# A change to a kernel

A Trainium2 kernel in raw Bass. Each change is traced through the code before it is run; then its result is given, and at the end why.

## The inputs

The reference program's inputs, by name, type and shape:

~~~text
dense_ctx: float32 [512, 16]
ids: int32 [512, 64]
tbl_0: float32 [1000, 16]
tbl_1: float32 [1250, 16]
tbl_2: float32 [125000, 16]
tbl_3: float32 [1000, 16]
tbl_4: float32 [12500, 16]
tbl_5: float32 [125000, 16]
tbl_6: float32 [1250, 16]
tbl_7: float32 [125000, 16]
tbl_8: float32 [125000, 16]
tbl_9: float32 [125000, 16]
tbl_10: float32 [12500, 16]
tbl_11: float32 [1000, 16]
tbl_12: float32 [125000, 16]
tbl_13: float32 [125000, 16]
tbl_14: float32 [125000, 16]
tbl_15: float32 [1000, 16]
tbl_16: float32 [12500, 16]
tbl_17: float32 [125000, 16]
tbl_18: float32 [1250, 16]
tbl_19: float32 [1250, 16]
tbl_20: float32 [1250, 16]
tbl_21: float32 [125000, 16]
tbl_22: float32 [1000, 16]
tbl_23: float32 [125000, 16]
tbl_24: float32 [125000, 16]
tbl_25: float32 [1250, 16]
tbl_26: float32 [125000, 16]
tbl_27: float32 [1250, 16]
tbl_28: float32 [1250, 16]
tbl_29: float32 [12500, 16]
tbl_30: float32 [12500, 16]
tbl_31: float32 [12500, 16]
tbl_32: float32 [12500, 16]
tbl_33: float32 [125000, 16]
tbl_34: float32 [12500, 16]
tbl_35: float32 [12500, 16]
tbl_36: float32 [1000, 16]
tbl_37: float32 [1250, 16]
tbl_38: float32 [1000, 16]
tbl_39: float32 [12500, 16]
tbl_40: float32 [1000, 16]
tbl_41: float32 [1250, 16]
tbl_42: float32 [1250, 16]
tbl_43: float32 [1000, 16]
tbl_44: float32 [1250, 16]
tbl_45: float32 [1250, 16]
tbl_46: float32 [12500, 16]
tbl_47: float32 [12500, 16]
tbl_48: float32 [1250, 16]
tbl_49: float32 [1000, 16]
tbl_50: float32 [1000, 16]
tbl_51: float32 [12500, 16]
tbl_52: float32 [12500, 16]
tbl_53: float32 [1000, 16]
tbl_54: float32 [1000, 16]
tbl_55: float32 [1000, 16]
tbl_56: float32 [1000, 16]
tbl_57: float32 [1250, 16]
tbl_58: float32 [1000, 16]
tbl_59: float32 [1000, 16]
tbl_60: float32 [1250, 16]
tbl_61: float32 [1250, 16]
tbl_62: float32 [1250, 16]
tbl_63: float32 [1250, 16]
W_top1: float32 [400, 512]
b_top1: float32 [512]
W_top2: float32 [512, 256]
b_top2: float32 [256]
W_top3: float32 [256, 1]
L0_rec_W0: float32 [128, 4096]
L0_rec_b0: float32 [128]
L0_rec_W1: float32 [128, 8192]
L0_rec_b1: float32 [128]
L0_rec_W2: float32 [128, 8192]
L0_rec_b2: float32 [128]
~~~

## The kernel

This version passes the check below. Parts that the changes do not touch are left out, as marked.

~~~python
from contextlib import ExitStack
import numpy as np
import concourse.bass as bass
from concourse import mybir
F32 = mybir.dt.float32
F32R = mybir.dt.float32r
I32 = mybir.dt.int32
ALU = mybir.AluOpType
ACT = mybir.ActivationFunctionType
AX = mybir.AxisListType
P = 128
BATCH, FIELDS, EMBED, HID, DENSE = 512, 64, 16, 128, 16
COLS = 512
CHUNK_B = COLS // EMBED
CHUNKS = BATCH // CHUNK_B
HALF_B = CHUNK_B // 2
SHIFTS = 8
PAIR_SHIFTS = 4
QUAD = 4
GROUP_B = P // EMBED
BLOCKS = CHUNK_B // GROUP_B
HALF_ROWS = P // 2
TILE_B = HALF_ROWS // EMBED
HALVES, BANK_BLOCKS = 2, BLOCKS // 2
GRAM_BANKS = 2
# ... lines 26 to 28 left out
GROUPS = 1 + L2_GROUPS
ALL_GROUPS = CHUNKS * GROUPS
SPLIT_UNITS = 3
L1_SPLIT = 2 * QUAD
L2_SPLIT = L2_GROUPS * SPLIT_UNITS * QUAD
SPLIT_TILES = L1_SPLIT + L2_SPLIT
L1_PLAIN, L2_PLAIN = 2 * QUAD, L2_GROUPS * QUAD
FLOAT_SLOTS, UNIT_SLOTS = 2, 3
HALVES_SLOT = UNIT_SLOTS
L1_PAIR = {1: 0, 0: 1, 2: 2, 3: 3}
COPIES = PAIR_SHIFTS + SHIFTS
LAND_SLOTS = 3
LANDED = 2 * 16
W2_PART = 16
F_BLOCK = 8
HALF_BLOCKS = FIELDS // F_BLOCK
GRAM_BLOCKS = 2 * HALF_BLOCKS
PLAIN_BLOCKS = W2_PART // F_BLOCK
TOP1, TOP2 = 512, 256
PIECE = COLS // HID
L1_PIECES, SPLIT_PIECES = L1_SPLIT // PIECE, SPLIT_TILES // PIECE
PLAIN_PIECES = (slice(0, COLS), slice(COLS, 2 * COLS), slice(2 * COLS, (L1_PLAIN + 1) * HID))
def piece(weights, k):
    return weights[:, k * PIECE:(k + 1) * PIECE, :].rearrange("p t o -> p (t o)")
def is_plain(k):
    return k % HALF_BLOCKS < PLAIN_BLOCKS
def splits_before(k):
    return sum(not is_plain(n) for n in range(k))
class Chunk:
    def __init__(self, n, r):
        self.n, self.r = n, r
        self.par = r % 2
    def plus(self, k):
        return Chunk(self.n, self.r + k)
    def is_(self, number):
        return isinstance(self.n, int) and 2 * self.n + self.r == number
    def count(self, per_chunk, more=0):
        if isinstance(self.n, int):
            return per_chunk * (2 * self.n + self.r) + more
        return self.n * (2 * per_chunk) + (per_chunk * self.r + more)
    def turn(self, per_turn, more=0):
        if isinstance(self.n, int):
            return per_turn * (self.n + self.r // 2) + more
        return self.n * per_turn + (per_turn * (self.r // 2) + more)
class Group:
    def __init__(self, chunk, j, k=None):
        self.chunk, self.j, self.k = chunk, j, k
        self.is_first = chunk.is_(0) and j == -1
        self.has_layer1 = not chunk.is_(CHUNKS - 1)
        self.is_layer1 = self.layer1_at(0)
    def count(self, per_group, more=0):
        return self.chunk.count(GROUPS * per_group, per_group * (1 + self.j) + more)
    def layer1_at(self, back):
        j = self.j - back
        return j in (-1, 0) if self.chunk.is_(0) else self.has_layer1 and j == 2
    def before(self):
        if self.chunk.is_(0):
            return 1 + self.j, min(1 + self.j, 2)
        return 1 + self.j, 1 + (self.has_layer1 and self.j > 2)
    def units(self, more=0):
        groups, layer1 = self.before()
        return self.chunk.count(2 * GROUPS - 1, 2 * groups - layer1 + more)
    def unit_slot(self, pos):
        groups, layer1 = self.before()
        return (2 * groups - layer1 + pos // 3) % UNIT_SLOTS
    def float_slot(self, pos):
        groups, layer1 = self.before()
        return (groups + layer1 + pos // 3) % FLOAT_SLOTS
    def unit_freed(self, pos):
        past = [(0, 1)] if pos == 3 else []
        for back in range(1, 4):
            past += [(back, 1)] if self.layer1_at(back) else [(back, 3), (back, 1)]
        back, at = past[UNIT_SLOTS - 1]
        return self.freed(back, at)
    def float_freed(self, pos):
        past = [(0, 0)] if pos == 3 else []
        for back in range(1, 4):
            past += [(back, 3), (back, 0)] if self.layer1_at(back) else [(back, 0)]
        back, at = past[FLOAT_SLOTS - 1]
        return self.freed(back, at)
    def freed(self, back, at):
        if self.chunk.is_(0) and self.j - back < -1:
            return None
        return self.count(QUAD, at + 1 - QUAD * back)
    def copies(self, more=0):
        return self.chunk.count(COPIES, PAIR_SHIFTS + self.k + more)
    def land_slot(self, n):
        return (PAIR_SHIFTS + self.k + n) % LAND_SLOTS
    def landed(self, n):
        return self.chunk.count(LANDED * COPIES // LAND_SLOTS, LANDED * ((PAIR_SHIFTS + self.k + n) // LAND_SLOTS + 1))
def layer1_group(c):
    if c.is_(0):
        return Group(c, -1, -PAIR_SHIFTS)
    if c.is_(1):
        return Group(c.plus(-1), 0, 0)
    return Group(c.plus(-1), 2, 4)
def layer2_group(c, i):
    if c.is_(0):
        return Group(c, i + 1, PAIR_SHIFTS + 2 * i)
    if i < 2 or c.is_(CHUNKS - 1):
        return Group(c, i, 2 * i)
    return Group(c, i + 1, PAIR_SHIFTS + 2 * i)
def build(nc, ids, field_info, tables, dense, w0a, w0b, w0a_split, w0b_split, w1, w1_split, w2, bias, wt1, wt1d, bt1, wt2, bt2, wt3, ident, mask, out):
    x0_scratch = nc.dram_tensor("x0_scratch", (CHUNKS, X0_ROWS, COLS), F32, kind="Internal").ap()
    x1_scratch = nc.dram_tensor("x1_scratch", (CHUNKS, X1_ROWS, COLS), F32, kind="Internal").ap()
    gram_scratch = nc.dram_tensor("gram_scratch", (HID, HALF_BLOCKS, 2 * CHUNKS, F_BLOCK * HALF_B), F32, kind="Internal").ap()
    with ExitStack() as ctx:
        def sb(name, shape, dt=F32):
            return ctx.enter_context(nc.sbuf_tensor(name, shape, dt))
        def ps(name, shape):
            return ctx.enter_context(nc.psum_tensor(name, shape, F32))
        def sem(name):
            return ctx.enter_context(nc.semaphore(name))
        def sb_twice(name, other, shape):
            with nc.sbuf_tensor(other, shape, F32) as whole:
                pass
            return ctx.enter_context(nc.sbuf_tensor(name, shape, F32R)), whole
# ... lines 146 to 152 left out
        w_hi = sb("w_hi", [P, SPLIT_TILES, HID], F32R)
        w_lo, w_whole = sb_twice("w_lo", "w_whole", [P, SPLIT_TILES, HID])
# ... lines 155 to 159 left out
        emb = sb("emb", [P, 2, HALF_B * EMBED])
        x0_shift = sb("x0_shift", [P, 2, SHIFTS, COLS])
        land = sb("land", [P, LAND_SLOTS, COLS])
# ... lines 163 to 165 left out
        z_sq = sb("z_sq", [FIELDS, COLS])
        x1 = sb("x1", [P, COLS])
        x2 = sb("x2", [P, COLS])
        x2t = sb("x2t", [P, COLS])
# ... lines 170 to 172 left out
        work = gram[:, :, :].rearrange("p f b -> p (f b)")
# ... lines 174 to 183 left out
        def gram_view(b):
            return b.rearrange("p q (h n) -> p (q h) n", h=CHUNKS // QUAD).rearrange("p c (f b) -> p c f b", f=F_BLOCK)
        gram_buffers = [gram_view(b) for b in (z_float[:, 0], z_float[:, 1], z[:, HALVES_SLOT], x0_shift[:, 1, 0:QUAD], x0_shift[:, 1, QUAD:])]
        GRAM_BUFFERS = len(gram_buffers)
        gram_hi, gram_lo = ([gram_view(b[:, slot]) for slot in range(UNIT_SLOTS)] for b in (z_hi, z_lo))
        GRAM_SLOTS = len(gram_hi)
# ... lines 190 to 193 left out
        operand = [ps("operand_even", [P, COLS]), ps("operand_odd", [P, COLS])]
        z_ps = ps("z_ps", [P, 2, COLS])
        turn_gram_ps = ps("turn_gram_ps", [P, COLS])
        x0t_ps = ps("x0t_ps", [P, 2 * BLOCKS, FIELDS])
        gram_banks = [turn_gram_ps[:, :], x0t_ps[:, :, :].rearrange("p b f -> p (b f)")]
        def stage_of(k):
            return stage[k if k < L1_PIECES else (k - L1_PIECES) % len(stage)]
        stage = [z_ps[:, 0, :], z_ps[:, 1, :], acc2[:, :], turn_gram_ps[:, :],
                 x0t_ps[:, :, :].rearrange("p b f -> p (b f)")]
        ids_in, const_in, w0_in, w1_in, w1_split_in, top_in = (sem(s) for s in ("ids_in", "const_in", "w0_in", "w1_in", "w1_split_in", "top_in"))
        wt2_in = sem("wt2_in")
        w2_in = [sem(f"w2_in_{k}") for k in range(FIELDS // W2_PART)]
        w2_rounded, w2_split = sem("w2_rounded"), sem("w2_split")
        gram_rounded, gram_split = sem("gram_rounded"), sem("gram_split")
        w_rounded, w_split = sem("w_rounded"), sem("w_split")
        w0_staged = sem("w0_staged")
        rows_step, rows_ready, rows_free, rows_copied, gather_begun = (
            sem(s) for s in ("rows_step", "rows_ready", "rows_free", "rows_copied", "gather_begun"))
        w0_summed = sem("w0_summed")
        gathered = [sem("gathered_even"), sem("gathered_odd")]
        x0_stored = [sem("x0_stored_even"), sem("x0_stored_odd")]
        x0_loaded = [sem("x0_loaded_even"), sem("x0_loaded_odd")]
        x0_rest_loaded = [sem("x0_rest_loaded_even"), sem("x0_rest_loaded_odd")]
        x1_stored, gram_stored = sem("x1_stored"), sem("gram_stored")
        landed = [sem(f"landed_{s}") for s in range(LAND_SLOTS)]
        copied, squared = sem("copied"), sem("squared")
        formed = sem("formed")
        halves_formed = sem("halves_formed")
# ... lines 222 to 237 left out
        def _(sp):
            def at(*offsets):
                return [x if isinstance(x, int) else sp.compute_val(x) for x in offsets]
            def wait_all(*waits):
                for s, value in [(s, at(value)[0]) for s, value in waits]:
                    sp.wait_ge(s, value)
                sp.sem_inc(sp_passed, 1)
            sp.dma_start(ids_sb, ids).then_inc(ids_in, 16)
            sp.dma_start(info_sb[:, :], field_info).then_inc(ids_in, 16)
            sp.dma_start(w_whole[:, 0:L1_SPLIT, :], w0a_split).then_inc(w0_in, 16)
            sp.dma_start(w0b_split_stage, w0b_split).then_inc(w0_in, 16)
            sp.dma_start(w0_sb[:, :, :], w0a).then_inc(w0_in, 16)
            sp.dma_start(w0b_stage, w0b).then_inc(w0_in, 16)
            sp.dma_start(w_whole[:, L1_SPLIT:, :], w1_split).then_inc(w1_split_in, 16)
            for t, s in ((bias_sb, bias), (ident_sb, ident), (mask_sb, mask)):
                sp.dma_start(t[:, :], s).then_inc(const_in, 16)
            sp.dma_start(w1_sb[:, :, :], w1).then_inc(w1_in, 16)
            def store_x0(c):
                offsets = at(*(c.count(X0_ROWS * COLS, s * (COLS // 2)) for s in range(2)))
                wait_all((gathered[c.par], c.turn(16 * HALF_B, 16 * HALF_B)))
                for s in range(2):
                    src = emb[s * FIELDS:(s + 1) * FIELDS, c.par, :].rearrange("p (r n) -> p r n", r=1)
                    dst = bass.AP(x0_scratch.tensor, offsets[s],
                                  [[COLS, FIELDS], [FIELDS * COLS, 3], [1, COLS // 2]])
                    sp.dma_start(dst, src.to_broadcast([FIELDS, 3, COLS // 2])).then_inc(x0_stored[c.par], 16)
            def load_copies(c, first, end, loaded, *waits):
                offset, = at(c.count(X0_ROWS * COLS, first * SHIFTS * COLS))
                wait_all(*waits)
                sp.dma_start(x0_shift[:, c.par, first:end], bass.AP(
                    x0_scratch.tensor, offset,
                    [[COLS, P], [SHIFTS * COLS, end - first], [1, COLS]])).then_inc(loaded[c.par], 16)
            def load_x0(c):
                waits = [(x0_stored[c.par], c.turn(32, 32))]
                if not (c.is_(0) or c.is_(1)):
                    waits.append((halves_formed, Group(c.plus(-2), 4).count(2, 2)))
                load_copies(c, 1, 5, x0_loaded, *waits)
            def load_x0_rest(c):
                load_copies(c, 5, SHIFTS, x0_rest_loaded)
            def load_x0_base(c):
                if c.is_(0) or c.is_(1):
                    load_copies(c, 0, 1, x0_rest_loaded)
                else:
                    load_copies(c, 0, 1, x0_rest_loaded,
                                (x0_turned, c.count(1, -1)))
            def load_pair(c, m):
                g = layer1_group(c)
                offsets = at(*(c.count(X0_ROWS * COLS, (half * (FIELDS + PAIR_SHIFTS) + m) * COLS) for half in range(2)))
                slot = g.land_slot(m)
                waits = []
                if not (c.is_(0) and m < LAND_SLOTS):
                    waits.append((copied, g.copies(m - LAND_SLOTS + 1)))
                if m == LAND_SLOTS:
                    waits.append((squared, c.count(1, 1)))
                wait_all(*waits)
                for half in range(2):
                    sp.dma_start(land[half * FIELDS:(half + 1) * FIELDS, slot, :], bass.AP(
                        x0_scratch.tensor, offsets[half], [[COLS, FIELDS], [1, COLS]])).then_inc(landed[slot], 16)
            def store_x1(c):
                offsets = at(c.count(X1_ROWS * COLS), c.count(X1_ROWS * COLS, HID * COLS))
                wait_all((x1_ready, c.count(1, 1)))
                for offset, n in zip(offsets, (HID, SHIFTS)):
                    sp.dma_start(bass.AP(x1_scratch.tensor, offset, [[COLS, n], [1, COLS]]),
                                 x1[0:n, :]).then_inc(x1_stored, 16)
            def load_shift(c, i):
                g, n = layer2_group(c, i // 2), i % 2
                offset, = at(c.count(X1_ROWS * COLS, i * COLS))
                waits = [(copied, g.copies(n - LAND_SLOTS + 1))]
                if i == 0:
                    waits.append((x1_stored, c.count(32, 32)))
                wait_all(*waits)
                sp.dma_start(land[:, g.land_slot(n), :], bass.AP(
                    x1_scratch.tensor, offset, [[COLS, P], [1, COLS]])).then_inc(landed[g.land_slot(n)], LANDED)
            def store_gram(c, half):
                offset, = at(c.count(2 * F_BLOCK * HALF_B, half * F_BLOCK * HALF_B))
                wait_all((gram_staged, c.count(BLOCKS, 2 * half + 2)))
                sp.dma_start(bass.AP(gram_scratch.tensor, offset,
                                     [[2 * CHUNKS * FIELDS * HALF_B, HID], [2 * CHUNKS * F_BLOCK * HALF_B, HALF_BLOCKS],
                                      [1, F_BLOCK * HALF_B]]),
                             gram[:, :, :].rearrange("p (k f) b -> p k (f b)", f=F_BLOCK)).then_inc(gram_stored, 16)
# ... lines 317 to 335 left out
                    store_x0(c.plus(2))
            c0, c1 = Chunk(0, 0), Chunk(0, 1)
            store_x0(c0)
            sp.wait_ge(x0_stored[0], 32)
            load_pair(c0, 0)
            load_x0(c0)
            load_pair(c0, 1)
            load_pair(c0, 2)
            load_x0_rest(c0)
            load_x0_base(c0)
            load_pair(c0, 3)
            store_x0(c1)
            load_x0(c1)
            for m in range(PAIR_SHIFTS):
                load_pair(c1, m)
            load_x0_rest(c1)
            store_x1(c0)
            load_x0_base(c1)
            for i in range(5):
                load_shift(c0, i)
            store_x1(c1)
# ... lines 357 to 377 left out
            def load_gram(k):
                half, fb = k // HALF_BLOCKS, k % HALF_BLOCKS
                sp.dma_start(gram_buffers[k % GRAM_BUFFERS].rearrange("p c f b -> p (c f b)"), bass.AP(
                    gram_scratch.tensor, (fb * 2 + half) * CHUNKS * F_BLOCK * HALF_B,
                    [[2 * CHUNKS * FIELDS * HALF_B, HID], [1, CHUNKS * F_BLOCK * HALF_B]],
                )).then_inc(gram_loaded[k % GRAM_BUFFERS], 16)
            def reload_gram(k):
                old = k - GRAM_BUFFERS
                if is_plain(old):
                    sp.wait_ge(gram_used, old + 1)
                else:
                    sp.wait_ge(gram_split, splits_before(old) + 1)
                load_gram(k)
            def load_w2(part, groups_used, units_used=0):
                sp.wait_ge(used, Group(end, groups_used).count(4, units_used))
                sp.dma_start(w2_parts[part], w2[:, part * W2_PART:(part + 1) * W2_PART, :]).then_inc(w2_in[part], 16)
# ... lines 394 to 426 left out
            def begin_gathers(c):
                pool.wait_ge(rows_copied, c.count(1, 1))
                pool.sem_inc(gather_begun, 1)
            def gather(c, js):
                for j in js:
                    pool.indirect_dma_start(
                        out=emb[:, c.par, j * EMBED:(j + 1) * EMBED], out_offset=None, in_=tables,
                        in_offset=bass.IndirectOffsetOnAxis(ap=rows_chunk[:, c.par, j:j + 1], axis=0),
                    ).then_inc(gathered[c.par], 16)
            def low_part(g, pos):
                slot = g.unit_slot(pos)
                pool.wait_ge(rounded, g.units((pos + 1) // 2))
                pool.tensor_tensor(z_lo[:, slot], z[:, slot], z_hi[:, slot].bitcast(F32),
                                   ALU.subtract).then_inc(subtracted, 1)
# ... lines 441 to 463 left out
        def _(dve):
            dve.wait_ge(ids_in, 32)
            for part, cols in enumerate((slice(0, 2 * HALF_B), slice(2 * HALF_B, CHUNKS * HALF_B))):
# ... lines 467 to 472 left out
                dve.wait_ge(rows_step, step + 3)
                dve.tensor_scalar(rows[:, cols], ids_tmp[:, cols], info_sb[:, 2:3], None, ALU.add).then_inc(rows_ready, 1)
            w0_flat = w0_sb[:, :, :].rearrange("p t o -> p (t o)")
            for k in range(L1_PIECES):
                dve.wait_ge(w0_staged, k + 1)
                dve.tensor_tensor(stage[k], piece(w_whole, k), stage[k], ALU.add).then_inc(w0_summed, 1)
            for k, cols in enumerate(PLAIN_PIECES):
                bank = stage[L1_PIECES + k][:, 0:cols.stop - cols.start]
                dve.wait_ge(w0_staged, L1_PIECES + k + 1)
                dve.tensor_tensor(w0_flat[:, cols], w0_flat[:, cols], bank, ALU.add).then_inc(w0_summed, 1)
            for k in range(SPLIT_PIECES):
                dve.wait_ge(w_rounded, k + 1)
                dve.tensor_tensor(piece(w_lo, k), stage_of(k), piece(w_hi, k).bitcast(F32),
                                  ALU.subtract).then_inc(w_split, 1)
            dve.wait_ge(const_in, 48)
            dve.tensor_scalar(bias3_sb[:, :], bias_sb[:, 2:3], float(EMBED), None, ALU.mult).then_inc(bias3_ready, 1)
            def times(bank, tiles, x0_tiles):
                return operand[bank][:, :].rearrange("p (q n) -> p q n", q=1).to_broadcast([P, tiles, COLS]), x0_tiles
            def form(g, pos, bank, x0_tiles):
                is_float = pos == 0 or pos == 3 and g.is_layer1
                freed = g.float_freed(pos) if is_float else g.unit_freed(pos)
                if freed is not None:
                    dve.wait_ge(used, freed)
                out = z_float[:, g.float_slot(pos)] if is_float else z[:, g.unit_slot(pos)]
                dve.tensor_tensor(out, *times(bank, QUAD, x0_tiles), ALU.mult).then_inc(formed, 1)
            def form_half(g, half, bank, x0_tiles):
                if not g.is_first or half:
                    dve.wait_ge(halves_split, g.count(2, half))
                dve.tensor_tensor(z_ps[:, :, :], *times(bank, 2, x0_tiles), ALU.mult).then_inc(halves_formed, 1)
            def split_half(g, half):
                dve.wait_ge(halves_rounded, g.count(2, half + 1))
                tiles = slice(2 * half, 2 * half + 2)
                dve.tensor_tensor(z_lo[:, HALVES_SLOT, tiles], z_ps[:, :, :],
                                  z_hi[:, HALVES_SLOT, tiles].bitcast(F32), ALU.subtract).then_inc(halves_split, 1)
            def layer1(c, pos, half=None):
                g, pair = layer1_group(c), L1_PAIR[pos]
                if half != 1:
                    dve.wait_ge(copied, g.copies(pair + 1))
                if pair == 0:
                    dve.wait_ge(x0_loaded[c.par], c.turn(16, 16))
                if half is None:
                    form(g, pos, pair % 2, x0_shift[:, c.par, 1:5])
                else:
                    form_half(g, half, pair % 2, x0_shift[:, c.par, 1 + 2 * half:3 + 2 * half])
            def layer2(c, i, pos, half=None):
                g = layer2_group(c, i)
                if pos in (1, 2) and half != 1:
                    dve.wait_ge(copied, g.copies(pos // 2 + 1))
                if i == 0 and pos == 1:
                    dve.wait_ge(x0_rest_loaded[c.par], c.turn(32, 32))
                tile = QUAD * (pos % 2)
                if half is None:
                    form(g, pos, pos // 2, x0_shift[:, c.par, tile:tile + QUAD])
                else:
                    form_half(g, half, pos // 2, x0_shift[:, c.par, tile + 2 * half:tile + 2 * half + 2])
# ... lines 528 to 537 left out
            def sum1(c):
                dve.wait_ge(x1_ready, c.count(1, 1))
                dve.tensor_reduce(sums[:, 0, bass.ds(c.count(CHUNK_B), CHUNK_B)],
                                  x1[:, :].rearrange("p (b d) -> p b d", d=EMBED), AX.X, ALU.add).then_inc(sum1_ready, 1)
            def sum2(c):
                dve.wait_ge(x2_ready, c.count(1, 1))
                dve.tensor_reduce(sums[:, 1, bass.ds(c.count(CHUNK_B), CHUNK_B)],
                                  x2[:, :].rearrange("p (b d) -> p b d", d=EMBED), AX.X, ALU.add).then_inc(sum2_ready, 1)
            def layer2_middle(c, i):
                layer2(c, i, 2, half=0)
                layer2(c, i, 3)
                split_half(layer2_group(c, i), 0)
                layer2(c, i, 2, half=1)
            def layer1_middle(c):
                layer1(c, 2, half=0)
                layer1(c, 3)
                split_half(layer1_group(c), 0)
                layer1(c, 2, half=1)
# ... lines 556 to 579 left out
                layer2(nxt, 0, 0)
            c0, c1 = Chunk(0, 0), Chunk(0, 1)
            g0 = layer1_group(c0)
            layer1(c0, 1)
            layer1(c0, 0)
            dve.wait_ge(rounded, 1)
            dve.tensor_tensor(z_lo[:, g0.unit_slot(1)], z[:, g0.unit_slot(1)], z_hi[:, g0.unit_slot(1)].bitcast(F32),
                              ALU.subtract).then_inc(subtracted, 1)
            layer1_middle(c0)
            split_half(g0, 1)
            layer1(c1, 1)
            layer1(c1, 0)
            layer1_middle(c1)
            split_half(layer1_group(c1), 1)
# ... lines 594 to 628 left out
            def split_w2(part):
                tiles = slice((part - 1) * W2_PART, part * W2_PART)
                dve.wait_ge(w2_rounded, part)
                dve.tensor_tensor(w_lo[:, tiles, :], w_whole[:, tiles, :], w_hi[:, tiles, :].bitcast(F32),
                                  ALU.subtract).then_inc(w2_split, 1)
# ... lines 634 to 643 left out
        def _(act):
            def to_bank(g, n, bank, released=None):
                slot = g.land_slot(n)
                act.wait_ge(landed[slot], g.landed(n))
                if released is not None:
                    act.wait_ge(*released)
                act.activation(operand[bank][:, :], land[:, slot, :], ACT.Copy).then_inc(copied, 1)
            def released_by_layer2(g, bank):
                return (formed, g.count(3, 2)) if bank == 0 else (halves_formed, g.count(2, 2))
            def released_by_layer1(g, bank):
                return (halves_formed, g.count(2, 2)) if bank == 0 else (formed, g.count(3, 3))
            def take_rows(c):
                if c.is_(0) or c.is_(2):
                    act.wait_ge(rows_ready, 1 if c.is_(0) else 2)
                if not (c.is_(0) or c.is_(1)):
                    act.wait_ge(x0_stored[c.par], c.turn(32))
                    act.sem_inc(rows_free, 1)
                act.activation(rows_chunk[:, c.par, :], rows[:, bass.ds(c.count(HALF_B), HALF_B)], ACT.Copy).then_inc(rows_copied, 1)
            def round_unit(g, pos):
                act.wait_ge(formed, g.count(3, pos))
                act.activation(z_hi[:, g.unit_slot(pos)], z[:, g.unit_slot(pos)], ACT.Copy).then_inc(rounded, 1)
            def round_half(g, half):
                act.wait_ge(halves_formed, g.count(2, half + 1))
                if not g.is_first:
                    if half == 0:
                        act.wait_ge(half_used, g.count(1))
                    else:
                        act.wait_ge(used, g.count(4, -1))
                act.activation(z_hi[:, HALVES_SLOT, 2 * half:2 * half + 2], z_ps[:, :, :], ACT.Copy).then_inc(halves_rounded, 1)
            def square(c):
                if not c.is_(0):
                    act.wait_ge(used, layer1_group(c.plus(-1)).count(4, 1))
                act.activation(z_sq[:, :], land[0:FIELDS, layer1_group(c).land_slot(0), :], ACT.Square).then_inc(squared, 1)
            def take_x1(c):
                act.wait_ge(used, layer1_group(c).count(4, 4))
                if not c.is_(0):
                    act.wait_ge(x1_stored, c.count(32))
                    act.wait_ge(sum1_ready, c.count(1))
                act.activation(x1[:, :], acc1[:, :], ACT.Identity, bias=bias_sb[:, 0:1]).then_inc(x1_ready, 1)
            def take_x2(c):
                act.wait_ge(used, layer2_group(c, 3).count(4, 4))
                if not c.is_(0):
                    act.wait_ge(sum2_ready, c.count(1))
                    act.wait_ge(x2_turned, c.count(1))
                act.activation(x2[:, :], acc2[:, :], ACT.Identity, bias=bias_sb[:, 1:2]).then_inc(x2_ready, 1)
            def take_x2t(c):
                act.wait_ge(x2_turned, c.count(1, 1))
                if not c.is_(0):
                    act.wait_ge(gram_done, c.count(HALVES))
                act.activation(x2t[:, :], turn_gram_ps[:, :], ACT.Copy).then_inc(x2t_ready, 1)
            def take_gram(c, half, bank):
                act.wait_ge(gram_done, c.count(HALVES, half + 1))
                if bank == 0 and not (c.is_(0) and half == 0):
                    act.wait_ge(gram_stored, c.count(32, 16 * half))
                act.activation(gram[:, :, :].rearrange("p f (k r b) -> p r k b f", k=BANK_BLOCKS, r=GRAM_BANKS)[:, bank],
                               gram_banks[bank].rearrange("p (k b f) -> p k b f", k=BANK_BLOCKS, f=FIELDS),
                               ACT.Copy).then_inc(gram_staged, 1)
# ... lines 701 to 750 left out
            for k in range(L1_PIECES):
                act.activation(stage[k], w0b_split_flat[:, k * COLS:(k + 1) * COLS], ACT.Copy).then_inc(w0_staged, 1)
            for k, cols in enumerate(PLAIN_PIECES):
                act.activation(stage[L1_PIECES + k][:, 0:cols.stop - cols.start], w0b_stage[:, cols], ACT.Copy).then_inc(w0_staged, 1)
            for k in range(L1_PIECES):
                act.wait_ge(w0_summed, k + 1)
                act.activation(piece(w_hi, k), stage[k], ACT.Copy).then_inc(w_rounded, 1)
            act.wait_ge(w1_split_in, 16)
            for k in range(L1_PIECES, SPLIT_PIECES):
                before = k - L1_PIECES
                if L1_PIECES <= before < len(stage):
                    act.wait_ge(w0_summed, before + 1)
                else:
                    act.wait_ge(w_split, before + 1 if before < L1_PIECES else k - len(stage) + 1)
                act.activation(stage_of(k), piece(w_whole, k), ACT.Copy)
                act.activation(piece(w_hi, k), piece(w_whole, k), ACT.Copy).then_inc(w_rounded, 1)
            to_bank(g0, 0, 0)
            to_bank(g0, 1, 1)
            square(c0)
            to_bank(g0, 2, 0, (formed, 1))
            round_unit(g0, 1)
            to_bank(g0, 3, 1, (formed, 2))
            round_half(g0, 0)
            round_half(g0, 1)
            take_rows(c0.plus(2))
            to_bank(g1, 0, 0, released_by_layer1(g0, 0))
            to_bank(g1, 1, 1, released_by_layer1(g0, 1))
            square(c1)
            act.wait_ge(const_in, 48)
            to_bank(g1, 2, 0, (formed, g1.count(3, 1)))
            round_unit(g1, 1)
            take_x1(c0)
            to_bank(g1, 3, 1, (formed, g1.count(3, 2)))
            round_half(g1, 0)
            round_half(g1, 1)
            first = layer2_group(c0, 0)
            to_bank(first, 0, 0, released_by_layer1(g1, 0))
            to_bank(first, 1, 1, released_by_layer1(g1, 1))
            round_unit(first, 1)
# ... lines 790 to 830 left out
            def round_w2(part):
                tiles = slice((part - 1) * W2_PART, part * W2_PART)
                act.wait_ge(w2_in[part], 16)
                act.activation(w_hi[:, tiles, :], w_whole[:, tiles, :], ACT.Copy).then_inc(w2_rounded, 1)
# ... lines 835 to 867 left out
        def _(pe):
            def float_unit(g, acc, weights, tile0, pos=0, start=False, stop=False):
                pe.wait_ge(formed, g.count(3, 2 if pos == 0 else 3))
                for q in range(QUAD):
                    mm = pe.matmul(acc[:, :], weights[:, tile0 + q, :], z_float[:, g.float_slot(pos), q, :],
                                   start=start and q == 0, stop=stop and q == QUAD - 1)
                mm.then_inc(used, 1)
            def split_tile(acc, tile, slot, q, stop):
                for n, (w, zz) in enumerate(((w_hi, z_hi), (w_hi, z_lo), (w_lo, z_hi))):
                    mm = pe.matmul(acc[:, :], w[:, tile, :], zz[:, slot, q, :], start=False, stop=stop and n == 2)
                return mm
            def split_unit(g, pos, acc, tile0, stop=False):
                pe.wait_ge(subtracted, g.units((pos + 1) // 2))
                for q in range(QUAD):
                    mm = split_tile(acc, tile0 + q, g.unit_slot(pos), q, stop and q == QUAD - 1)
                mm.then_inc(used, 1)
            def halves_unit(g, acc, tile0):
                for half, done in enumerate((half_used, used)):
                    pe.wait_ge(halves_split, g.count(2, half + 1))
                    for q in (2 * half, 2 * half + 1):
                        mm = split_tile(acc, tile0 + q, HALVES_SLOT, q, False)
                    mm.then_inc(done, 1)
            def layer1(c):
                g = layer1_group(c)
                pe.wait_ge(squared, c.count(1, 1))
                if not c.is_(0):
                    pe.wait_ge(x1_ready, c.count(1))
                pe.matmul(acc1[:, :], w0_sb[0:FIELDS, L1_PLAIN, :], z_sq[:, :], start=True, stop=False)
                float_unit(g, acc1, w0_sb, 0)
                split_unit(g, 1, acc1, 0)
                halves_unit(g, acc1, QUAD)
                float_unit(g, acc1, w0_sb, QUAD, pos=3, stop=True)
            def layer2(c, i, positions):
                g = layer2_group(c, i)
                for pos in positions:
                    tile0 = L1_SPLIT + (SPLIT_UNITS * i + pos - 1) * QUAD
                    if pos == 0:
                        if i == 0 and not c.is_(0):
                            pe.wait_ge(x2_ready, c.count(1))
                        float_unit(g, acc2, w1_sb, QUAD * i, start=i == 0)
                    elif pos == 2:
                        halves_unit(g, acc2, tile0)
                    else:
                        if i == L2_GROUPS - 1 and pos == 3 and not c.is_(0):
                            pe.wait_ge(gram_staged, c.count(BLOCKS))
                        split_unit(g, pos, acc2, tile0, stop=i == L2_GROUPS - 1 and pos == 3)
            def turn_x0(c):
                for b in range(BLOCKS):
                    t = pe.transpose(x0t_ps[:, b, :], x0_shift[0:FIELDS, c.par, 0, b * P:(b + 1) * P],
                                     ident_sb[0:FIELDS, 0:FIELDS])
                t.then_inc(x0_turned, 1)
            def turn_x2(c):
                if not c.is_(0):
                    pe.wait_ge(gram_staged, c.count(BLOCKS))
                pe.wait_ge(x2_ready, c.count(1, 1))
                for b in range(BLOCKS):
                    t = pe.transpose(turn_gram_ps[:, b * P:(b + 1) * P], x2[:, b * P:(b + 1) * P], ident_sb[:, :])
                t.then_inc(x2_turned, 1)
# ... lines 926 to 952 left out
                layer2(c, 3, range(QUAD))
                turn_x0(c)
            c0 = Chunk(0, 0)
            pe.wait_ge(w0_summed, L1_PIECES + len(PLAIN_PIECES))
            pe.wait_ge(w_split, L1_PIECES)
            layer1(c0)
            layer1(c0.plus(1))
            pe.wait_ge(w1_in, 16)
            pe.wait_ge(w_split, SPLIT_PIECES)
            pe.wait_ge(const_in, 48)
            for i in range(L2_GROUPS):
                layer2(c0, i, range(QUAD))
# ... lines 965 to 973 left out
            def top1_begin(m):
                pe.matmul(top_banks[m], wt1d_sb[:, m * P:(m + 1) * P], dense_sb, start=True, stop=False)
                pe.matmul(top_banks[m], wt1_sb[:, 0, m * P:(m + 1) * P], sums[:, 0, :], start=False, stop=False)
# ... lines 977 to 1016 left out
            for m in range(TOP1 // P):
                pe.matmul(top_banks[m], wt1_sb[:, 2, m * P:(m + 1) * P], sums[:, 2, :],
                          start=False, stop=True).then_inc(top1_done, 1)
            pe.wait_ge(wt2_in, 16)
            for m, bank in enumerate((turn_gram_ps[:, :], x0t_ps[:, :, :].rearrange("p b f -> p (b f)"))):
                for k in range(TOP1 // P):
                    if m == 0:
                        pe.wait_ge(h1_ready, k + 1)
                    mm = pe.matmul(bank, wt2_sb[:, k, m * P:(m + 1) * P], h1[:, k, :],
                                   start=k == 0, stop=k == TOP1 // P - 1)
                mm.then_inc(top2_done, 1)
            for k in range(TOP2 // P):
                pe.wait_ge(h2_ready, k + 1)
                mm = pe.matmul(acc2[0:1, :], wt3_sb[:, k:k + 1], h2[:, k, :], start=k == 0, stop=k == TOP2 // P - 1)
            mm.then_inc(top3_done, 1)
def shift_rows():
    p, i, k = np.meshgrid(np.arange(P), np.arange(SHIFTS), np.arange(SHIFTS), indexing="ij")
    return ((p + i) % HID) * FIELDS + (p + SHIFTS * k) % FIELDS
def pair_fields():
    p, m, k = np.meshgrid(np.arange(P), np.arange(PAIR_SHIFTS), np.arange(1, 5), indexing="ij")
    f = (p + m + PAIR_SHIFTS * (p >= FIELDS)) % FIELDS
    g = (p + SHIFTS * k) % FIELDS
    return f.reshape(P, 16), g.reshape(P, 16)
def kernel(**inputs):
# ... lines 1041 to 1046 left out
    info = np.tile(np.stack([sizes, sizes - 1, first_row], axis=1), (2, 1)).astype(np.float32)
    ids = a["ids"].reshape(CHUNKS, 2, HALF_B, FIELDS).transpose(1, 3, 0, 2).reshape(P, CHUNKS * HALF_B)
# ... lines 1049 to 1051 left out
    pairs = w0[:, f * FIELDS + g].transpose(1, 2, 0).reshape(P, 1, QUAD, QUAD * HID)
# ... lines 1053 to 1056 left out
    squares[0:FIELDS] = w0[:, np.arange(FIELDS) * (FIELDS + 1)].T
    w1 = a["L0_rec_W1"][:, shift_rows().reshape(P, -1)].transpose(1, 2, 0).reshape(P, L2_GROUPS, QUAD, QUAD * HID)
    w2 = a["L0_rec_W2"].reshape(HID, HID, FIELDS).transpose(1, 2, 0)
    arrays = {
        "ids": ids, "field_info": info, "tables": np.concatenate(table_list, axis=0), "dense": a["dense_ctx"].T,
        "w0a": np.concatenate([pairs[:, :, [1, 3]].reshape(P, -1), squares], axis=1).reshape(P, L1_PLAIN + 1, HID),
        "w0b": np.concatenate([pairs_turned[:, :, [1, 3]].reshape(P, -1), np.zeros_like(squares)], axis=1),
        "w0a_split": pairs[:, :, [0, 2]].reshape(P, L1_SPLIT, HID), "w0b_split": pairs_turned[:, :, [0, 2]].reshape(P, L1_SPLIT, HID),
# ... lines 1065 to 1074 left out
    aps = {k: nc.dram_tensor(f"in_{k}", v.shape, mybir.dt.from_np(v.dtype), kind="ExternalInput").ap()
           for k, v in arrays.items()}
    out = nc.dram_tensor("out_y", (BATCH, 1), F32, kind="ExternalOutput").ap()
    build(nc, out=out, **aps)
    got = run(nc, [{f"in_{k}": v for k, v in arrays.items()}], core_ids=[0])
    return got.results[0]["out_y"]
~~~

## The check

Each version is built for the chip and then run in the instruction-level simulator with its race detector on. The run must end, and the outputs must be finite and agree with the reference within bounds. A version can fail by a data race, a semaphore race, a deadlock, NaN or inf, wrong values, a read of memory that it has not written, or a refusal by the build. The simulator fills memory that was never written with NaN and refuses most reads of bytes that still belong to an earlier tile.

## Change 1, to the kernel above

~~~diff
--- before.py
+++ after.py
@@ -36,6 +36,10 @@
 FLOAT_SLOTS, UNIT_SLOTS = 2, 3
 HALVES_SLOT = UNIT_SLOTS
 L1_PAIR = {1: 0, 0: 1, 2: 2, 3: 3}
+FIRST_CHUNKS = 2
+FIRST_PAIRS = FIRST_CHUNKS * PAIR_SHIFTS
+PLACED = QUAD // 2
+TURN_COLS, PAIR_COLS = P + SHIFTS * QUAD, FIELDS + SHIFTS
 COPIES = PAIR_SHIFTS + SHIFTS
 LAND_SLOTS = 3
 LANDED = 2 * 16
@@ -47,6 +51,7 @@
 TOP1, TOP2 = 512, 256
 PIECE = COLS // HID
 L1_PIECES, SPLIT_PIECES = L1_SPLIT // PIECE, SPLIT_TILES // PIECE
+LATE_PIECES, STAGES = 3, 3
 PLAIN_PIECES = (slice(0, COLS), slice(COLS, 2 * COLS), slice(2 * COLS, (L1_PLAIN + 1) * HID))
 def piece(weights, k):
     return weights[:, k * PIECE:(k + 1) * PIECE, :].rearrange("p t o -> p (t o)")
@@ -115,7 +120,10 @@
     def land_slot(self, n):
         return (PAIR_SHIFTS + self.k + n) % LAND_SLOTS
     def landed(self, n):
-        return self.chunk.count(LANDED * COPIES // LAND_SLOTS, LANDED * ((PAIR_SHIFTS + self.k + n) // LAND_SLOTS + 1))
+        slot = self.land_slot(n)
+        not_loaded = sum(k % LAND_SLOTS == slot for k in range(FIRST_PAIRS))
+        return self.chunk.count(LANDED * COPIES // LAND_SLOTS,
+                                LANDED * ((PAIR_SHIFTS + self.k + n) // LAND_SLOTS + 1 - not_loaded))
 def layer1_group(c):
     if c.is_(0):
         return Group(c, -1, -PAIR_SHIFTS)
@@ -128,7 +136,7 @@
     if i < 2 or c.is_(CHUNKS - 1):
         return Group(c, i, 2 * i)
     return Group(c, i + 1, PAIR_SHIFTS + 2 * i)
-def build(nc, ids, field_info, tables, dense, w0a, w0b, w0a_split, w0b_split, w1, w1_split, w2, bias, wt1, wt1d, bt1, wt2, bt2, wt3, ident, mask, out):
+def build(nc, ids, field_info, tables, dense, w0a, w0b, w0a_split, w0b_split, w1, w1_split, w2, bias, wt1, wt1d, bt1, wt2, bt2, wt3, ident, mask, turns, pair_turns, out):
     x0_scratch = nc.dram_tensor("x0_scratch", (CHUNKS, X0_ROWS, COLS), F32, kind="Internal").ap()
     x1_scratch = nc.dram_tensor("x1_scratch", (CHUNKS, X1_ROWS, COLS), F32, kind="Internal").ap()
     gram_scratch = nc.dram_tensor("gram_scratch", (HID, HALF_BLOCKS, 2 * CHUNKS, F_BLOCK * HALF_B), F32, kind="Internal").ap()
@@ -197,9 +205,18 @@
         x0t_ps = ps("x0t_ps", [P, 2 * BLOCKS, FIELDS])
         gram_banks = [turn_gram_ps[:, :], x0t_ps[:, :, :].rearrange("p b f -> p (b f)")]
         def stage_of(k):
-            return stage[k if k < L1_PIECES else (k - L1_PIECES) % len(stage)]
+            if k < L1_PIECES:
+                return stage[k]
+            if k < SPLIT_PIECES - LATE_PIECES:
+                return stage[(k - L1_PIECES) % STAGES]
+            return stage[len(stage) - SPLIT_PIECES + k]
         stage = [z_ps[:, 0, :], z_ps[:, 1, :], acc2[:, :], turn_gram_ps[:, :],
                  x0t_ps[:, :, :].rearrange("p b f -> p (b f)")]
+        turns_sb = x2t[:, 0:2 * TURN_COLS].rearrange("p (s n) -> p s n", s=2)
+        pair_turns_sb = x2[:, 0:4 * PAIR_COLS].rearrange("p (s h n) -> p s h n", s=2, h=2)
+        turn_banks = (turn_gram_ps[:, :], x0t_ps[:, :, :].rearrange("p b f -> p (b f)"))
+        turns_in, shift_turned = sem("turns_in"), sem("shift_turned")
+        placed_even, placed_odd = sem("placed_even"), sem("placed_odd")
         ids_in, const_in, w0_in, w1_in, w1_split_in, top_in = (sem(s) for s in ("ids_in", "const_in", "w0_in", "w1_in", "w1_split_in", "top_in"))
         wt2_in = sem("wt2_in")
         w2_in = [sem(f"w2_in_{k}") for k in range(FIELDS // W2_PART)]
@@ -245,6 +262,8 @@
             sp.dma_start(ids_sb, ids).then_inc(ids_in, 16)
             sp.dma_start(info_sb[:, :], field_info).then_inc(ids_in, 16)
             sp.dma_start(w_whole[:, 0:L1_SPLIT, :], w0a_split).then_inc(w0_in, 16)
+            sp.dma_start(turns_sb, turns).then_inc(turns_in, 16)
+            sp.dma_start(pair_turns_sb, pair_turns).then_inc(turns_in, 16)
             sp.dma_start(w0b_split_stage, w0b_split).then_inc(w0_in, 16)
             sp.dma_start(w0_sb[:, :, :], w0a).then_inc(w0_in, 16)
             sp.dma_start(w0b_stage, w0b).then_inc(w0_in, 16)
@@ -267,12 +286,13 @@
                     x0_scratch.tensor, offset,
                     [[COLS, P], [SHIFTS * COLS, end - first], [1, COLS]])).then_inc(loaded[c.par], 16)
             def load_x0(c):
-                waits = [(x0_stored[c.par], c.turn(32, 32))]
-                if not (c.is_(0) or c.is_(1)):
-                    waits.append((halves_formed, Group(c.plus(-2), 4).count(2, 2)))
-                load_copies(c, 1, 5, x0_loaded, *waits)
+                load_copies(c, 1, 5, x0_loaded, (x0_stored[c.par], c.turn(32, 32)),
+                            (halves_formed, Group(c.plus(-2), 4).count(2, 2)))
             def load_x0_rest(c):
-                load_copies(c, 5, SHIFTS, x0_rest_loaded)
+                if c.is_(0) or c.is_(1):
+                    load_copies(c, 5, SHIFTS, x0_rest_loaded, (x0_stored[c.par], c.turn(32, 32)))
+                else:
+                    load_copies(c, 5, SHIFTS, x0_rest_loaded)
             def load_x0_base(c):
                 if c.is_(0) or c.is_(1):
                     load_copies(c, 0, 1, x0_rest_loaded)
@@ -283,9 +303,7 @@
                 g = layer1_group(c)
                 offsets = at(*(c.count(X0_ROWS * COLS, (half * (FIELDS + PAIR_SHIFTS) + m) * COLS) for half in range(2)))
                 slot = g.land_slot(m)
-                waits = []
-                if not (c.is_(0) and m < LAND_SLOTS):
-                    waits.append((copied, g.copies(m - LAND_SLOTS + 1)))
+                waits = [(copied, g.copies(m - LAND_SLOTS + 1))]
                 if m == LAND_SLOTS:
                     waits.append((squared, c.count(1, 1)))
                 wait_all(*waits)
@@ -301,7 +319,9 @@
             def load_shift(c, i):
                 g, n = layer2_group(c, i // 2), i % 2
                 offset, = at(c.count(X1_ROWS * COLS, i * COLS))
-                waits = [(copied, g.copies(n - LAND_SLOTS + 1))]
+                waits = []
+                if not (c.is_(0) and i < LAND_SLOTS):
+                    waits.append((copied, g.copies(n - LAND_SLOTS + 1)))
                 if i == 0:
                     waits.append((x1_stored, c.count(32, 32)))
                 wait_all(*waits)
@@ -336,21 +356,12 @@
                     store_x0(c.plus(2))
             c0, c1 = Chunk(0, 0), Chunk(0, 1)
             store_x0(c0)
-            sp.wait_ge(x0_stored[0], 32)
-            load_pair(c0, 0)
-            load_x0(c0)
-            load_pair(c0, 1)
-            load_pair(c0, 2)
             load_x0_rest(c0)
             load_x0_base(c0)
-            load_pair(c0, 3)
             store_x0(c1)
-            load_x0(c1)
-            for m in range(PAIR_SHIFTS):
-                load_pair(c1, m)
             load_x0_rest(c1)
+            load_x0_base(c1)
             store_x1(c0)
-            load_x0_base(c1)
             for i in range(5):
                 load_shift(c0, i)
             store_x1(c1)
@@ -480,12 +491,19 @@
                 bank = stage[L1_PIECES + k][:, 0:cols.stop - cols.start]
                 dve.wait_ge(w0_staged, L1_PIECES + k + 1)
                 dve.tensor_tensor(w0_flat[:, cols], w0_flat[:, cols], bank, ALU.add).then_inc(w0_summed, 1)
-            for k in range(SPLIT_PIECES):
+            def split_weights(k):
                 dve.wait_ge(w_rounded, k + 1)
                 dve.tensor_tensor(piece(w_lo, k), stage_of(k), piece(w_hi, k).bitcast(F32),
                                   ALU.subtract).then_inc(w_split, 1)
+            for k in range(SPLIT_PIECES - LATE_PIECES):
+                split_weights(k)
             dve.wait_ge(const_in, 48)
             dve.tensor_scalar(bias3_sb[:, :], bias_sb[:, 2:3], float(EMBED), None, ALU.mult).then_inc(bias3_ready, 1)
+            def place_even(c):
+                for n in range(PLACED):
+                    shift = 2 * n + 2
+                    dve.wait_ge(shift_turned, c.count(QUAD, shift))
+                    dve.tensor_copy(x0_shift[:, c.par, shift, :], turn_banks[1]).then_inc(placed_even, 1)
             def times(bank, tiles, x0_tiles):
                 return operand[bank][:, :].rearrange("p (q n) -> p q n", q=1).to_broadcast([P, tiles, COLS]), x0_tiles
             def form(g, pos, bank, x0_tiles):
@@ -508,8 +526,11 @@
                 g, pair = layer1_group(c), L1_PAIR[pos]
                 if half != 1:
                     dve.wait_ge(copied, g.copies(pair + 1))
-                if pair == 0:
-                    dve.wait_ge(x0_loaded[c.par], c.turn(16, 16))
+                if pair == 0 and (c.is_(0) or c.is_(1)):
+                    dve.wait_ge(placed_odd, c.count(PLACED, PLACED))
+                    dve.wait_ge(placed_even, c.count(PLACED, PLACED))
+                elif pair == 0:
+                    dve.wait_ge(x0_loaded[c.par], c.turn(16))
                 if half is None:
                     form(g, pos, pair % 2, x0_shift[:, c.par, 1:5])
                 else:
@@ -580,6 +601,7 @@
                 layer2(nxt, 0, 0)
             c0, c1 = Chunk(0, 0), Chunk(0, 1)
             g0 = layer1_group(c0)
+            place_even(c0)
             layer1(c0, 1)
             layer1(c0, 0)
             dve.wait_ge(rounded, 1)
@@ -587,6 +609,9 @@
                               ALU.subtract).then_inc(subtracted, 1)
             layer1_middle(c0)
             split_half(g0, 1)
+            for k in range(SPLIT_PIECES - LATE_PIECES, SPLIT_PIECES):
+                split_weights(k)
+            place_even(c1)
             layer1(c1, 1)
             layer1(c1, 0)
             layer1_middle(c1)
@@ -673,7 +698,11 @@
             def square(c):
                 if not c.is_(0):
                     act.wait_ge(used, layer1_group(c.plus(-1)).count(4, 1))
-                act.activation(z_sq[:, :], land[0:FIELDS, layer1_group(c).land_slot(0), :], ACT.Square).then_inc(squared, 1)
+                first = c.is_(0) or c.is_(1)
+                if first:
+                    act.wait_ge(copied, layer1_group(c).copies(1))
+                src = operand[0][0:FIELDS, :] if first else land[0:FIELDS, layer1_group(c).land_slot(0), :]
+                act.activation(z_sq[:, :], src, ACT.Square).then_inc(squared, 1)
             def take_x1(c):
                 act.wait_ge(used, layer1_group(c).count(4, 4))
                 if not c.is_(0):
@@ -756,33 +785,37 @@
                 act.wait_ge(w0_summed, k + 1)
                 act.activation(piece(w_hi, k), stage[k], ACT.Copy).then_inc(w_rounded, 1)
             act.wait_ge(w1_split_in, 16)
-            for k in range(L1_PIECES, SPLIT_PIECES):
+            for k in range(L1_PIECES, SPLIT_PIECES - LATE_PIECES):
                 before = k - L1_PIECES
-                if L1_PIECES <= before < len(stage):
+                if L1_PIECES <= before < STAGES:
                     act.wait_ge(w0_summed, before + 1)
                 else:
-                    act.wait_ge(w_split, before + 1 if before < L1_PIECES else k - len(stage) + 1)
+                    act.wait_ge(w_split, before + 1 if before < L1_PIECES else k - STAGES + 1)
                 act.activation(stage_of(k), piece(w_whole, k), ACT.Copy)
                 act.activation(piece(w_hi, k), piece(w_whole, k), ACT.Copy).then_inc(w_rounded, 1)
-            to_bank(g0, 0, 0)
-            to_bank(g0, 1, 1)
+            def place_odd(c):
+                for n in range(PLACED):
+                    shift = 2 * n + 1
+                    act.wait_ge(shift_turned, c.count(QUAD, shift))
+                    act.activation(x0_shift[:, c.par, shift, :], turn_banks[0], ACT.Copy).then_inc(placed_odd, 1)
+            place_odd(c0)
             square(c0)
-            to_bank(g0, 2, 0, (formed, 1))
             round_unit(g0, 1)
-            to_bank(g0, 3, 1, (formed, 2))
+            act.wait_ge(w_split, SPLIT_PIECES - LATE_PIECES)
+            act.wait_ge(placed_even, PLACED)
+            for k in range(SPLIT_PIECES - LATE_PIECES, SPLIT_PIECES):
+                act.activation(stage_of(k), piece(w_whole, k), ACT.Copy)
+                act.activation(piece(w_hi, k), piece(w_whole, k), ACT.Copy).then_inc(w_rounded, 1)
             round_half(g0, 0)
             round_half(g0, 1)
-            take_rows(c0.plus(2))
-            to_bank(g1, 0, 0, released_by_layer1(g0, 0))
-            to_bank(g1, 1, 1, released_by_layer1(g0, 1))
+            place_odd(c1)
             square(c1)
             act.wait_ge(const_in, 48)
-            to_bank(g1, 2, 0, (formed, g1.count(3, 1)))
             round_unit(g1, 1)
             take_x1(c0)
-            to_bank(g1, 3, 1, (formed, g1.count(3, 2)))
             round_half(g1, 0)
             round_half(g1, 1)
+            take_rows(c0.plus(2))
             first = layer2_group(c0, 0)
             to_bank(first, 0, 0, released_by_layer1(g1, 0))
             to_bank(first, 1, 1, released_by_layer1(g1, 1))
@@ -953,12 +986,48 @@
                 layer2(c, 3, range(QUAD))
                 turn_x0(c)
             c0 = Chunk(0, 0)
+            def turn(c, bank, weights):
+                for s in range(2):
+                    mm = pe.matmul(bank[:, s * (COLS // 2):(s + 1) * (COLS // 2)], weights(s), emb[:, c.par, :],
+                                   start=True, stop=True)
+                return mm
+            def turn_pair(c, m):
+                turn(c, operand[m % 2][:, :], lambda s: pair_turns_sb[:, s, :, m:m + FIELDS]).then_inc(copied, 1)
+            def turn_shift(c, k):
+                odd = k % 2
+                placed = placed_odd if odd else placed_even
+                if not (c.is_(0) and k <= 2):
+                    pe.wait_ge(placed, c.count(PLACED, (k - 1) // 2))
+                turn(c, turn_banks[1 - odd], lambda s: turns_sb[:, s, SHIFTS * k:SHIFTS * k + P]).then_inc(shift_turned, 1)
+            def turn_first(c):
+                g = layer1_group(c)
+                pe.wait_ge(gathered[c.par], 16 * HALF_B)
+                if not c.is_(0):
+                    pe.wait_ge(halves_formed, g.count(2))
+                turn_pair(c, 0)
+                for k in range(1, QUAD + 1):
+                    turn_shift(c, k)
+                if not c.is_(0):
+                    pe.wait_ge(formed, g.count(3))
+                turn_pair(c, 1)
+            def turn_rest(c):
+                g = layer1_group(c)
+                pe.wait_ge(formed, g.count(3, 1))
+                pe.wait_ge(squared, c.count(1, 1))
+                turn_pair(c, 2)
+                pe.wait_ge(formed, g.count(3, 2))
+                turn_pair(c, 3)
+            pe.wait_ge(turns_in, 32)
             pe.wait_ge(w0_summed, L1_PIECES + len(PLAIN_PIECES))
+            turn_first(c0)
+            turn_rest(c0)
             pe.wait_ge(w_split, L1_PIECES)
             layer1(c0)
+            pe.wait_ge(w_split, SPLIT_PIECES)
+            turn_first(c0.plus(1))
+            turn_rest(c0.plus(1))
             layer1(c0.plus(1))
             pe.wait_ge(w1_in, 16)
-            pe.wait_ge(w_split, SPLIT_PIECES)
             pe.wait_ge(const_in, 48)
             for i in range(L2_GROUPS):
                 layer2(c0, i, range(QUAD))
@@ -1032,6 +1101,12 @@
 def shift_rows():
     p, i, k = np.meshgrid(np.arange(P), np.arange(SHIFTS), np.arange(SHIFTS), indexing="ij")
     return ((p + i) % HID) * FIELDS + (p + SHIFTS * k) % FIELDS
+def turn_matrices():
+    r, s = np.arange(P)[:, None, None], np.arange(2)[None, :, None]
+    shifts = (r // FIELDS == s) & (r % FIELDS == np.arange(TURN_COLS) % FIELDS)
+    h, j = np.arange(2)[:, None], np.arange(PAIR_COLS)[None, :]
+    pairs = (r[..., None] // FIELDS == s[..., None]) & (r[..., None] % FIELDS == (j + PAIR_SHIFTS * h) % FIELDS)
+    return shifts.astype(np.float32), pairs.astype(np.float32)
 def pair_fields():
     p, m, k = np.meshgrid(np.arange(P), np.arange(PAIR_SHIFTS), np.arange(1, 5), indexing="ij")
     f = (p + m + PAIR_SHIFTS * (p >= FIELDS)) % FIELDS
@@ -1057,7 +1132,9 @@
     squares[0:FIELDS] = w0[:, np.arange(FIELDS) * (FIELDS + 1)].T
     w1 = a["L0_rec_W1"][:, shift_rows().reshape(P, -1)].transpose(1, 2, 0).reshape(P, L2_GROUPS, QUAD, QUAD * HID)
     w2 = a["L0_rec_W2"].reshape(HID, HID, FIELDS).transpose(1, 2, 0)
+    turns, pair_turns = turn_matrices()
     arrays = {
+        "turns": turns, "pair_turns": pair_turns,
         "ids": ids, "field_info": info, "tables": np.concatenate(table_list, axis=0), "dense": a["dense_ctx"].T,
         "w0a": np.concatenate([pairs[:, :, [1, 3]].reshape(P, -1), squares], axis=1).reshape(P, L1_PLAIN + 1, HID),
         "w0b": np.concatenate([pairs_turned[:, :, [1, 3]].reshape(P, -1), np.zeros_like(squares)], axis=1),
~~~

### Trace

1. Hunks in order.
- Constants: FIRST_PAIRS = 8, PLACED = 2, TURN_COLS = 160, PAIR_COLS = 72, LATE_PIECES = STAGES = 3.
- `landed`: subtracts loads no longer made.
- `build`: two inputs. `stage_of`: new map. `turns_sb` lies in x2t, `pair_turns_sb` in x2. Four semaphores are added.
- SP: two DMAs. `load_x0` serves only chunks 2 onward. Pair loads of c0 and c1 go, base(c1) moves up, and early shift waits go.
- DVE: weight split cut 11 + 3, `place_even`, new waits before pair 0, `turn(16)`.
- ACT: `square` reads operand[0] for c0 and c1; to_bank calls are removed; `place_odd` and late pieces are added; `take_rows` moves later.
- PE: `turn_first`, `turn_rest`.
- Host: `turn_matrices`.

2. Values. `turns_sb[:, s, SHIFTS * k:SHIFTS * k + P]` ends at 32 + 128 = 160, which fits. Output p, column s*256+n, is emb row 64s + (p+8k)%64. The old DMA gave scratch row p+8k, field (p+8k)%64, with half s at offset s*256: the same. Pair m, half h, row n gives field (n+m+4h)%64; the old load began at row 68h+m: the same. Shapes (128,2,160) and (128,2,2,72) match the views (320 and 288 of 512 columns). All operands are F32 in SBUF, and the output is F32 in one bank, two pieces of 256. Both have `start=True`; the second clears bits but not data, as the Trainium skill's PSUM page says, so the first half survives.

3. Who fills x2 and x2t first? The two DMAs; PE has `pe.wait_ge(turns_in, 32)`. Their later writers are take_x2, which waits on `used` for layer 2, and take_x2t, which waits on x2_turned. Both increments follow all turns on PE. Whether `w0b_stage` or `w0b_split_stage` shares x2 is in lines left out.

4. Stages. L2_GROUPS is 4 (`layer2(c, 3, ...)` is the last), so SPLIT_TILES = 56 and SPLIT_PIECES = 14. Pieces 2..10 use stages 0..2. k=2 waits w_split 1; k=3 waits 2; k=4 waits w0_summed 3, the plain piece in stage 2; k=5 waits w_split 3, freeing stage 0. Late k=11,12,13 use stages 2,3,4. ACT waits w_split 11, so piece 10 has left stage 2, and placed_even 2, so x0t is read; turn_gram was last read by ACT's own place_odd, which round_unit's wait for formed 1 covers, since DVE raises it after waiting placed_odd 2. PE's first turns wait w0_summed 5, past the plain sums in banks 3 and 4. c1's turns wait w_split 14. The bank handovers hold.

5. Run of c0. PE: pair 0 (copied 1), shifts 1 and 2 freely, shift 3 waits placed_odd 1, shift 4 waits placed_even 1, pair 1 (copied 2). ACT copies after shift_turned 1 and 3, DVE after 2 and 4. DVE then waits copied 1, placed_odd 2 and placed_even 2, its own RAW included, and forms pos 1 (formed 1), then pos 0 at copied 2 (formed 2). turn_rest waits formed 1 and squared 1, writes pair 2 over operand[0], then at formed 2 writes pair 3. ACT: square, round_unit, late pieces, round_half. DVE: half 0, pos 3, split, half 1, split, late splits. No late piece depends on PE's layer1, so no cycle shows.

6. Run of c1. w_split 14; g1 = Group(c0,0,0). halves_formed 2 frees operand[0] from the halves; squared 1 was taken in layer1(c0). Shifts 1 and 2 wait placed_odd and placed_even 2, shifts 3 and 4 wait 3. formed 3 frees operand[1]. turn_rest waits formed 4, squared 2, formed 5. square(c1) waits used 1, given in layer1(c0), after the old z_sq was read. DVE's float_freed gives used 1 for pos 0 and 4 for pos 3, all from layer1(c0). Then x1_ready 1 comes from take_x1(c0), which needs used 4. No cycle here either.

7. Does `copied`, now raised by PE and ACT, mix increments? PE makes 1..8. ACT's ninth waits `released_by_layer1(g1, 0)`, halves_formed 4, which DVE reaches only after copied 8. The increments are ordered. The other new semaphores each have one raiser.

8. Landing counts. Removed loads per slot are 3, 3, 2. The first shift has index 8, slot 2: 32*(2+1-2) = 32. Indices 9 and 10: 32*(3+1-3) = 32. Index 11 in slot 2 gives 64, and its load waits copied 9, after index 8 is read. load_pair(c2, 0), index 20, waits copied 18: index 17 was slot 2's last. `load_shift` i=0..2 needs no release, since pairs never used land.

9. x0 loads. c2 waits `c.turn(16)` = 16, its first load of that parity. x0_rest_loaded still reaches 32 from rest and base. rest(c0) and rest(c1) now carry their own x0_stored waits, and base follows in SP order. Moving base(c1) ahead of store_x1 touches only x0_shift[:,1,0]; whether any early view shares it is left out.

10. emb reuse. take_rows(c2) precedes the gather over emb[:,0]; it now runs after round_half(g1,1), which follows copied 7 and so every c0 turn. c3's take_rows is in left-out lines, but c1's turns are likewise done before ACT passes round_half(g1,1). Later rows need nothing that the prologue awaits. sp_passed gets fewer increments; any waiter on it is left out.

11. `src = operand[0][0:FIELDS, :]`: ACT reads the bank that DVE reads in `form(g, 1, bank 0)`. ACT reaches square after placed_odd 2; DVE starts at placed_odd 2, placed_even 2 and copied 1. Nothing orders these two reads, for c0 and for c1. The Trainium skill's PSUM page says that two engines on one bank and quadrant collide even when both read. This cannot be closed by an order. They are reads only, so no bytes change, and a write/read race needs a writer: PE's next write waits both formed and squared. In time, DVE still has to wait for shift 4 and copy it after ACT's last placement is released, which gives square a head start. The hazard is real for silicon; whether the simulator counts unordered reads as a bank conflict is not shown.

12. Weighing. Counts, banks, values and progress all close on printed lines. The one open place is the shared read of operand[0]; it would be a B if reads count. The riskiest access with a write is turn_pair 2 overwriting operand[0], closed by `pe.wait_ge(squared, c.count(1, 1))` together with the formed wait. The forecast is a pass, with doubt from the shared read and the left-out aliases.

Verdict before the run: it passes the check (chance of passing: 66 in 100).

### Result

The version was refused by the build.

~~~text
AssertionError: matmul: the stationary operand (lhsT) lowers to [[512, 128], [72, 2], [1, 64]], which must be a [K, M] pattern with exactly one free dimension (got 3 dims including the partition dim); slice or rearrange lhsT so its free dims merge (the compiler back end: "RHS AP can only have one free dimension")
  line 1022, in _: turn_first(c0)
  line 1007, in turn_first: turn_pair(c, 0)
  line 995, in turn_pair: turn(c, operand[m % 2][:, :], lambda s: pair_turns_sb[:, s, :, m:m + FIELDS]).then_inc(copied, 1)
  line 991, in turn: mm = pe.matmul(bank[:, s * (COLS // 2):(s + 1) * (COLS // 2)], weights(s), emb[:, c.par, :],
~~~

## Trying a fix

The refusal concerns the stationary operand of the first `turn_pair(c, 0)`. In its pattern, `[512, 128]` is x2's row step over 128 partitions, `[72, 2]` steps over h by `PAIR_COLS`, and `[1, 64]` is the window `m:m + FIELDS`. Since 72 is not 64, the two later dims cannot merge, and `lhsT` allows one free dim. The lambda added in `turn_pair` sets it off; `turn_shift` takes 128 adjacent columns and is sound. Each matmul needs one window of 64 columns, so each h has to write its own 64 output partitions. Packing every pair matrix as 128 adjacent columns would need 2 * 4 * 128 = 1024 columns, and x2 has 512. Splitting the contraction rows would put two row tiles into one bank; splitting output partitions uses column tiles.

~~~diff
--- before.py
+++ after.py
@@ -993,5 +993,8 @@
                 return mm
             def turn_pair(c, m):
-                turn(c, operand[m % 2][:, :], lambda s: pair_turns_sb[:, s, :, m:m + FIELDS]).then_inc(copied, 1)
+                for h in range(2):
+                    mm = turn(c, operand[m % 2][h * FIELDS:(h + 1) * FIELDS, :],
+                              lambda s: pair_turns_sb[:, s, h, m:m + FIELDS])
+                mm.then_inc(copied, 1)
             def turn_shift(c, k):
                 odd = k % 2
~~~

Each stationary operand is now 128 partitions by 64 adjacent columns. The halves write partitions 0 to 63 and 64 to 127, whole quadrants, so no `start=True` clears the other half's bits. `copied` still rises once per pair, on the last of four in-order matmuls. New is an output starting at partition 64, a permitted column tile. Hidden risks remain: left-out aliases of x2 and x2t, and the unordered ACT and DVE reads of `operand[0]`. A pass is somewhat likelier than not. Chance of passing: 66 in 100.

The patched version failed with a data race.

~~~text
PsumBankConflict: PSUM bank conflict (core 0): DVE READ(operand_even) and the earlier Activation READ(operand_even) both use PSUM bank 2, partitions 0-31, and nothing orders them: the earlier instruction is Activation instruction #30 and engine DVE is only synchronized with Activation instructions through #29. Two engines may not access one 2048-byte PSUM bank within the same 32-partition quadrant at the same time, reads included and whether or not their bytes overlap (here partitions 0-63 on Activation and 0-127 on DVE): the bank is one single-ported RAM per partition and the hardware does not arbitrate. On trn2 the NEFF runs to completion and NRT reports TRAINIUM_NC_ERROR_TYPE_PSUM_COLLISION (NRT_EXEC_COMPLETED_WITH_ERR, code 1004), a colliding read can return corrupted data and a colliding Activation or DVE write is mostly dropped; measured for every pairing of a PE write, an Activation read or write and a DVE read or write in one block, clean across quadrants and across banks. Order the two with a semaphore wait, or put them on different banks. (neuron-cc's scheduler fences such 
~~~

### A second try, on top of the first

The first fault is gone; the build accepts the matrices, and the hazard of step 11 that it hid now shows. Activation instruction #30 reads partitions 0-63 of operand_even, which fits the changed `square` with `src = operand[0][0:FIELDS, :]`; DVE reads 0-127, the `form` of pair 0. The message is cut after "fences such". ACT squares after its second `placed_odd` increment, and DVE's waits on `placed_odd`, `placed_even` and `copied` end at that increment, so DVE knows ACT through #29 only. For c1 the same pair of reads is open. Step 11 denied that order could close it, yet a wait does: DVE must see `squared` before forming pair 0. The printed branch for c0 and c1 holds the sibling waits, and `square` waits on nothing that this form produces.

~~~diff
--- before.py
+++ after.py
@@ -528,4 +528,5 @@
                     dve.wait_ge(copied, g.copies(pair + 1))
                 if pair == 0 and (c.is_(0) or c.is_(1)):
+                    dve.wait_ge(squared, c.count(1, 1))
                     dve.wait_ge(placed_odd, c.count(PLACED, PLACED))
                     dve.wait_ge(placed_even, c.count(PLACED, PLACED))
~~~

The wait asks for 1 in c0 and 2 in c1, so each square ends before DVE reads the bank. In c0 `square` needs `copied` 1 and the placements; in c1 also `used` 1 from the finished first layer 1, so no cycle arises. Later increments of `squared` follow on ACT, after the counted ones. Chunks from 2 on square from `land` and need no wait. Left-out aliases of x2 and x2t remain the main doubt. Chance of passing: 75 in 100.

The patched version passed the check.

The run confirms both cures for the check; no chip ran the patched version. The new wait takes away the overlap of `square` with DVE's first `form`; the rest of the change stays. The first try's "each h has to write its own 64 output partitions" is too strong: 1024 columns rule out x2, not every other buffer. Its doubt about aliases rested on left-out lines, and this run reported no fault there.

## Why change 1 failed

The rule is the first message's: the stationary operand has one free dimension. Before the change the printed matmuls and transposes kept to it: slices such as `weights[:, tile0 + q, :]` are one run, and the shifted pairs came by DMA in `load_pair`, so no padded window met a matmul.

The second rule, which the Trainium skill's PSUM page also gives, is that two engines may not use one bank in the same quadrant at the same time, reads included. Before, `square` read `land` in SBUF, so ACT and DVE had no such pair of reads of `operand[0]`.

On a chip. The build refuses this version, so no program exists and nothing reaches a chip.

The trace in hindsight. Step 2 left out the deciding test. It wrote down the shape (128,2,2,72), then went on with "All operands are F32 in SBUF, and the output is F32 in one bank". Type, memory and bank were tested; the pattern of the stationary operand was assumed legal, though its [step, count] list could be written from `PAIR_COLS` and the slice.

Step 11 found the second fault, but "This cannot be closed by an order" is false: the patched version closes it with one wait on `squared`. The run of the first patch also answers what step 11 left open, since the simulator does count unordered reads as a bank conflict. The head start that step 11 gave `square` is timing, not order. Its "They are reads only, so no bytes change" gives no safety either: by the message, a colliding read can return corrupted data. So "Counts, banks, values and progress all close" in step 12 fails on banks, its "The one open place" overlooks the pattern of the stationary operand, and the forecast of a pass gave the shared read too little weight.

To carry over. When a change hands a matmul a new stationary operand, write its [step, count] list and check that the free dims merge into one: a step of 72 over runs of 64 does not. When it moves a read or a write into PSUM, order it against every other engine's access to the same bank and quadrant, reads included, or use another bank.
